# A change to a kernel

A Trainium2 kernel in raw Bass. Each change is traced through the code before it is run; then its result is given, and at the end why.

## The inputs

From the reference program:

~~~python
kernel_name = 'mk_xattn_ffn_d2_seqx_r4_1d6c0f'
~~~

The reference program's inputs, by name, type and shape:

~~~text
x: float32 [16, 128, 256]
ctx_1024: float32 [16, 128, 256]
fside_Bx16xSxS2_0: float32 [16, 16, 128, 128]
fside_SxS2_0: float32 [128, 128]
mask_BxS2_bf0: bool [16, 128]
mask_SxS2_bk0: bool [128, 128]
L0_xattn_Wq: float32 [256, 256]
L0_xattn_bq: float32 [256]
L0_xattn_Wk: float32 [256, 256]
L0_xattn_bk: float32 [256]
L0_xattn_Wv: float32 [256, 256]
L0_xattn_bv: float32 [256]
L0_xattn_Wo: float32 [256, 256]
L0_xattn_bo: float32 [256]
L0_ffn_gate_w: float32 [14, 256]
L0_ffn_w1: float32 [14, 256, 512]
L0_ffn_b1: float32 [14, 512]
L0_ffn_w2: float32 [14, 512, 256]
L0_ffn_b2: float32 [14, 256]
L1_xattn_Wq: float32 [256, 256]
L1_xattn_Wk: float32 [256, 256]
L1_xattn_Wv: float32 [256, 256]
L1_xattn_Wo: float32 [256, 256]
L1_ffn_Wfc_s: float32 [256, 1024]
L1_ffn_bfc_s: float32 [1024]
L1_ffn_Wproj_s: float32 [1024, 256]
L1_ffn_bproj_s: float32 [256]
L1_ffn_Wr: float32 [256, 8]
L1_ffn_Wfc: float32 [8, 256, 1024]
L1_ffn_bfc: float32 [8, 1024]
L1_ffn_Wproj: float32 [8, 1024, 256]
L1_ffn_bproj: float32 [8, 256]
~~~

## The kernel

This version passes the check below. Parts that the changes do not touch are left out, as marked.

~~~python
from contextlib import ExitStack
import concourse.bass as bass
from concourse import mybir
F32 = mybir.dt.float32
I32 = mybir.dt.int32
U32 = mybir.dt.uint32
U8 = mybir.dt.uint8
ALU = mybir.AluOpType
ACT = mybir.ActivationFunctionType
AX = mybir.AxisListType
P = 128
B = 16
D = 256
DC = D // P
H = 16
HD = D // H
HG = 4
NG = H // HG
VW = 2 * HD
BIG = 3.0e38
ROUND = 1.5 * 2.0 ** 23
EPS = 1e-5
TOPK = 2
PIECE = 512
# ... lines 25 to 30 stand in the diff
STORE_ORDER = (0, 1, 10, 2, 11, 3, 4, 12, 5, 13, 6, 7, 14, 8, 9, 15)
def max_slots(experts):
    return (TOPK * B * P + experts * (P - 1)) // P
class Moe:
    def __init__(self, layer, experts, hidden, w1, w2, b2, act):
        self.layer, self.E, self.F, self.w1, self.w2, self.b2, self.act = layer, experts, hidden, w1, w2, b2, act
        self.FC = hidden // P
# ... lines 38 to 40 left out
def build(nc, a, out):
    with ExitStack() as top:
        top.enter_context(nc.allow_non_contiguous_dma(reason="small tables of the router"))
        names, phase_sems = [0], []
        def sem(name):
            names[0] += 1
            phase_sems.append(nc.alloc_semaphore(f"{name}_{names[0]}"))
            return phase_sems[-1]
# ... lines 49 to 59 left out
        c["X"] = sb("X", [P, B, D])
        c["Hn"] = sb("Hn", [P, B, D])
        c["mhalf"] = sb("mhalf", [P, B])
        c["LG1"] = sb("LG1", [P, B, 8])
        c["ident"] = sb("ident", [P, P])
        c["before"] = sb("before", [P, P])
        c["ones"] = sb("ones", [P, P])
        c["vecT1"] = sb("vecT1", [P, 72])
# ... lines 68 to 78 left out
        with ExitStack() as keep:
# ... lines 80 to 101 left out
            shared = shared_weights(nc, alloc(top, "right"), moe1)
            attention1(nc, sem, alloc, a, c, routing, shared, moe1)
# ... lines 104 to 107 left out
        shared_expert(nc, sem, alloc, c, moe1, routing, weights, shared)
        end_phase()
        experts(nc, sem, alloc, c, moe1, routing, weights, shared, out)
        end_phase()
def attention0(nc, sem, alloc, a, c, weights, moe):
    E = moe.E
    with ExitStack() as stack:
        sb = alloc(stack)
        two, groups = range(2), range(NG)
# ... lines 117 to 122 left out
        U = sb("U", [P, H, P])
# ... lines 124 to 148 left out
        bank = [stack.enter_context(nc.psum_tensor(f"attn0_bank{i}", [P, 512], F32)) for i in range(8)]
        S, TE, O, IN, Y = bank[0:4], bank[4], bank[5], bank[6], bank[7]
        K, HT = S[0], S[1]
        w_bank = [TE, S[2], O, O, S[2], S[3], S[2], S[3]]
        table0, table1 = Y, S[0]
# ... lines 154 to 166 left out
        mn_ready, e_ready, et_done, eT_ready, o_done = (
            [sem(f"{name}{g}") for g in groups] for name in ("mn_ready", "e_ready", "et_done", "eT_ready", "o_done"))
# ... lines 169 to 172 left out
        ve_ready, rs_ready, nm_ready, h_ready = sem("ve_ready"), sem("rs_ready"), sem("nm_ready"), sem("h_ready")
# ... lines 174 to 185 left out
        def scores_of(h):
            return S[(h % 8) // 2][:, (2 * (h // 8) + h % 2) * P:(2 * (h // 8) + h % 2 + 1) * P]
        def group_of(b):
            return next(g for g, (first, last) in enumerate(LN_GROUPS) if first <= b < last)
        @block.sync
        def _(sp):
            def load_x(g):
                some = slice(*LN_GROUPS[g])
                sp.dma_start(c["X"][:, some], a["x"].rearrange("b t d -> t b d")[:, some]).then_inc(x_loaded[g], 16)
# ... lines 195 to 209 left out
            def store_h(b):
                sp.wait_ge(h_ready, b + 1)
                sp.dma_start(token_rows(c["hn"], b), c["Hn"][:, b]).then_inc(c["hn_stored"][0], 16)
# ... lines 213 to 227 left out
            for b in range(2, B):
                sp.wait_ge(in_done, b - 1)
                load_ctx(b)
                for half in two:
                    sp.wait_ge(mn_ready[2 * half + 1], b - 1)
# ... lines 233 to 238 left out
            for half in two:
                sp.wait_ge(mn_ready[2 * half + 1], B - 1)
# ... lines 241 to 245 left out
        def _(pool):
# ... lines 247 to 256 left out
                pool.tensor_scalar(xn[b % 2][:], c["X"][:, b], c["rstd"][:, b:b + 1], c["nmr"][:, b:b + 1],
                                   ALU.mult, ALU.add).then_inc(xn_ready, 1)
            def add_bo(b):
# ... lines 260 to 262 left out
                pool.tensor_tensor(c["X"][:, b], c["X"][:, b], c["bo"][:], ALU.add).then_inc(xb_ready, 1)
            def bias(b, half):
# ... lines 265 to 269 left out
            def layer_norm(b):
# ... lines 271 to 277 left out
                pool.tensor_scalar(c["Hn"][:, b], c["X"][:, b], rs[:], nm[:], ALU.mult, ALU.add).then_inc(h_ready, 1)
# ... lines 279 to 318 left out
        def _(pe):
            def turn_w(m):
# ... lines 321 to 323 left out
                elif m in (4, 5):
                    pe.wait_ge(mn_ready[3], B)
# ... lines 326 to 339 left out
            def turn_vec1():
                pe.wait_ge(late_loaded, 16 * 4)
                pe.wait_ge(mn_ready[2], B)
                pe.transpose(table1[:, 0:72], vec1[:], c["ident"][0:72, 0:72]).then_inc(vec1_turned, 1)
# ... lines 344 to 366 left out
            def project_k(b):
                if b == 0:
                    pe.wait_ge(w_ready, 2)
                else:
                    pe.wait_ge(mn_ready[0], b)
                    pe.wait_ge(mn_ready[2], b)
# ... lines 373 to 388 left out
            def scores(b):
# ... lines 390 to 392 left out
                if b >= 1:
                    pe.wait_ge(mn_ready[1], b)
                    pe.wait_ge(mn_ready[3], b)
# ... lines 396 to 403 left out
            def turn_e(b, g):
                pe.wait_ge(e_ready[g], b + 1)
                if g >= 1:
                    pe.wait_ge(eT_ready[g - 1], b + 1)
                elif b >= 1:
                    pe.wait_ge(eT_ready[3], b)
# ... lines 410 to 412 left out
            def outputs(b, g):
# ... lines 414 to 419 left out
                pe.wait_ge(eT_ready[g], b + 1)
# ... lines 421 to 443 left out
            def turn_h(b):
                pe.wait_ge(h_ready, b + 1)
                if has(b + 3):
                    pe.wait_ge(mn_ready[0], b + 4)
                    pe.wait_ge(mn_ready[2], b + 4)
# ... lines 449 to 513 left out
        def _(act):
# ... lines 515 to 526 left out
            def in_out(b):
# ... lines 528 to 530 left out
                act.activation(xcT[b % 2][:].rearrange("p c t -> p (c t)"), IN[:], ACT.Copy).then_inc(xcT_ready, 1)
            def q_out(b):
# ... lines 533 to 537 left out
                for ch in range(DC):
                    last = act.activation(qT[b % 2][:, ch], IN[:, ch * P:(ch + 1) * P], ACT.Identity,
                                          bias=c["bqs"][:, ch:ch + 1], scale=scale)
                last.then_inc(q_ready, 1)
            def exps(b, g):
                act.wait_ge(mn_ready[g], b + 1)
# ... lines 544 to 548 left out
            def et_out(b, g):
# ... lines 550 to 552 left out
                act.activation(ET[:, HG * g:HG * g + HG].rearrange("p h t -> p (h t)"), TE[:], ACT.Copy
                               ).then_inc(eT_ready[g], 1)
# ... lines 555 to 586 left out
        def _(dve):
            def ln_scales(g):
                first, end = LN_GROUPS[g]
# ... lines 590 to 599 left out
                dve.tensor_scalar(c["nmr"][:, first:end], c["MV"][:, first:end, 1], EPS, None, ALU.add).then_inc(var_ready, 1)
            def mask(first, end, step):
# ... lines 602 to 604 left out
                dve.tensor_tensor(amb[:, some], amb[:, some], bcast(amh[:].rearrange("p (o s) -> p o s", o=1), [P, end - first, P]),
                                  ALU.add).then_inc(amb_ready, 1)
            def tables():
                dve.wait_ge(made, 3)
                dve.tensor_reduce(c["side"][:], c["hmask"][:].rearrange("p (r j) -> p j r", j=2), AX.X, ALU.add
# ... lines 610 to 614 left out
            def second_mask():
# ... lines 616 to 619 left out
                dve.tensor_reduce(c["rowany"][:], m1f[:], AX.X, ALU.max)
            def vec1_out():
                dve.wait_ge(vec1_turned, 1)
                dve.tensor_copy(c["vecT1"][:], table1[:, 0:72])
# ... lines 624 to 636 left out
            def v_out(b):
# ... lines 638 to 643 left out
                dve.tensor_tensor(vaug[b % 2][:, :, 0:HD], Y[:, 0:D].rearrange("p (h d) -> p h d", d=HD),
                                  c["bv"][:].rearrange("p (h d) -> p h d", d=HD), ALU.add).then_inc(v_ready, 1)
            def minima(b, g):
# ... lines 647 to 650 left out
                for h in range(HG * g, HG * g + HG):
                    last = dve.tensor_tensor_reduce(U[:, h], scores_of(h), fs[b % 2][:, h],
                                                    -twice, BIG, ALU.add, ALU.min, mn[b % 2][:, h:h + 1])
                last.then_inc(mn_ready[g], 1)
            def et_out(b):
# ... lines 656 to 659 left out
                dve.tensor_copy(ET[:, HG * g:HG * g + HG].rearrange("p h t -> p (h t)"), TE[:]).then_inc(eT_ready[g], 1)
# ... lines 661 to 675 left out
            def turned(b):
# ... lines 677 to 679 left out
                dve.tensor_copy(onT[:].rearrange("p c t -> p (c t)"), Y[:, 0:D]).then_inc(onT_ready, 1)
            def residual(b):
                dve.wait_ge(wo_done, b + 1)
                dve.wait_ge(xb_ready, b + 1)
                dve.tensor_tensor(c["X"][:, b], c["X"][:, b], Y[:, 0:D], ALU.add).then_inc(x_ready, 1)
            def stats(b):
                dve.wait_ge(x_ready, b + 1)
                dve.bn_stats(st[:], c["X"][:, b]).then_inc(st_ready, 1)
                dve.wait_ge(st_ready, b + 1)
                if b >= 2:
                    dve.wait_ge(h_ready, b - 1)
                dve.bn_aggr(mv[b % 2][:], st[:]).then_inc(mv_ready, 1)
            def logits_out(b):
                dve.wait_ge(lg_done, b + 1)
                dve.tensor_copy(LG[:, b], IN[:, 0:E]).then_inc(lg_ready, 1)
# ... lines 695 to 737 left out
def attention1(nc, sem, alloc, a, c, routing, shared, moe):
    E = moe.E
    with ExitStack() as stack:
        sb = alloc(stack)
        two, groups = range(2), range(NG)
# ... lines 743 to 749 left out
        U = sb("U", [P, H, P])
# ... lines 751 to 759 left out
        mv, mva = ([sb(f"{name}{i}", [P, 2]) for i in two] for name in ("mv", "mva"))
        ve, vea = sb("ve", [P, 1]), sb("vea", [P, 1])
        rs, rsa = sb("rs", [P, 1]), sb("rsa", [P, 1])
        nm, nma = sb("nm", [P, 1]), sb("nma", [P, 1])
# ... lines 764 to 769 stand in the diff
        k_loaded, v_loaded = [sem(f"k_loaded{i}") for i in two], [sem(f"v_loaded{i}") for i in two]
        kzero_ready, vones_ready, v_ready = sem("kzero_ready"), sem("vones_ready"), sem("v_ready")
        y_got = [sem(f"y_got{i}") for i in range(4)]
        y1_ready, y12_ready, clip_ready, xadd_ready = sem("y1_ready"), sem("y12_ready"), sem("clip_ready"), sem("xadd_ready")
        sta_ready, mva_ready = sem("sta_ready"), sem("mva_ready")
# ... lines 775 to 780 stand in the diff
        rz_ready, on_ready = sem("rz_ready"), sem("on_ready")
        onT_done, onT_ready, wo_done = sem("onT_done"), sem("onT_ready"), sem("wo_done")
        x_ready, st_ready, mv_ready = sem("x_ready"), sem("st_ready"), sem("mv_ready")
        ve_ready, rs_ready, nm_ready, h_ready = sem("ve_ready"), sem("rs_ready"), sem("nm_ready"), sem("h_ready")
# ... lines 785 to 789 left out
        def scores_of(h):
            return S[(h % 8) // 2][:, (2 * (h // 8) + h % 2) * P:(2 * (h // 8) + h % 2 + 1) * P]
        @block.sync
        def _(sp):
# ... lines 794 to 797 left out
            def store_h(b):
                sp.wait_ge(h_ready, b + 1)
                sp.dma_start(token_rows(c["hn"], b), c["Hn"][:, b]).then_inc(c["hn_stored"][1], 16)
# ... lines 801 to 805 left out
            for b in range(B):
# ... lines 807 to 820 left out
                if b == 3:
                    load_shared(sp, a, shared)
# ... lines 823 to 825 left out
        def _(pool):
            def normed(b):
# ... lines 828 to 836 left out
                pool.tensor_scalar(xn[b % 2][:], c["X"][:, b], rsa[:], nma[:], ALU.mult, ALU.add).then_inc(xn_ready, 1)
            def layer_norm(b):
# ... lines 839 to 845 left out
                pool.tensor_scalar(c["Hn"][:, b], c["X"][:, b], rs[:], nm[:], ALU.mult, ALU.add).then_inc(h_ready, 1)
            def add_moe(b):
# ... lines 848 to 851 left out
                pool.tensor_tensor(c["X"][:, b], c["X"][:, b], y1, ALU.add).then_inc(xadd_ready, 1)
# ... lines 853 to 874 left out
        def _(pe):
            def bring(b):
# ... lines 877 to 881 left out
                for i in range(DC):
                    last = pe.transpose(IN[:, i * P:(i + 1) * P], xn[b % 2][:, i * P:(i + 1) * P], c["ident"][:])
                last.then_inc(in_done, 1)
            def project_q(b):
                pe.wait_ge(xT_ready, b + 1)
                for co in range(DC):
                    for ci in range(DC):
                        last = pe.matmul(IN[:, co * P:(co + 1) * P], wq[:, ci, co * P:(co + 1) * P], xT[b % 2][:, ci],
                                         start=(ci == 0), stop=(ci == DC - 1))
                last.then_inc(q_done, 1)
            def scores(b):
# ... lines 893 to 895 left out
                if b >= 1:
                    for g in groups:
                        pe.wait_ge(mn_ready[g], b)
                for ch in range(DC):
                    for r in range(4):
                        rows = slice(32 * r, 32 * r + 32)
                        last = pe.matmul(S[r][:, ch * 2 * P:(ch + 1) * 2 * P], qT[par][rows, ch],
                                         kside[par][rows, ch].rearrange("p j s -> p (j s)"), start=True, stop=True)
                last.then_inc(s_done, 1)
            def turn_e(b, g):
                pe.wait_ge(e_ready[g], b + 1)
                if g >= 1:
                    pe.wait_ge(eT_ready[g - 1], b + 1)
                elif b >= 1:
                    pe.wait_ge(eT_ready[3], b)
                for j in range(HG):
                    last = pe.transpose(TE[:, j * P:(j + 1) * P], E_[:, HG * g + j], c["ident"][:])
                last.then_inc(et_done[g], 1)
            def outputs(b, g):
# ... lines 915 to 918 left out
                pe.wait_ge(eT_ready[g], b + 1)
# ... lines 920 to 923 left out
            def turn_back(b):
                pe.wait_ge(oT_ready, b + 1)
                for g in groups:
                    last = pe.transpose(O[:, g * P:(g + 1) * P], oT[:, g], c["ident"][:])
                last.then_inc(ob_done, 1)
            def turn_out(b):
# ... lines 930 to 934 left out
                for i in range(DC):
                    last = pe.transpose(Y[:, i * P:(i + 1) * P], on[:, i * P:(i + 1) * P], c["ident"][:])
                last.then_inc(onT_done, 1)
            def project_out(b):
                pe.wait_ge(onT_ready, b + 1)
                for ci in range(DC):
                    last = pe.matmul(Y[:, 0:D], onT[:, ci], wo[:, ci], start=(ci == 0), stop=(ci == DC - 1))
                last.then_inc(wo_done, 1)
            def turn_h(b):
                pe.wait_ge(h_ready, b + 1)
                if has(b + 3):
                    pe.wait_ge(q_ready, b + 4)
                else:
                    pe.wait_ge(hT_ready, b)
# ... lines 949 to 954 stand in the diff
                    pe.wait_ge(x_ready, b + 2)
                else:
                    pe.wait_ge(lg_ready, b)
                for i in range(DC):
                    last = pe.matmul(Y[:, 0:E], hT[:, i], wr[:, i], start=(i == 0), stop=(i == DC - 1))
                last.then_inc(lg_done, 1)
# ... lines 961 to 974 stand in the diff
                    bring(b + 1)
                if has(b - 1):
                    for g in groups:
                        outputs(b - 1, g)
                if has(b):
# ... lines 980 to 989 stand in the diff
        def _(act):
            act.activation(warm[:], c["mhalf"][:, 0:1], ACT.Exp)
            def in_out(b):
                act.wait_ge(in_done, b + 1)
                if b >= 2:
                    act.wait_ge(q_done, b - 1)
                act.activation(xT[b % 2][:].rearrange("p c t -> p (c t)"), IN[:, 0:D], ACT.Copy).then_inc(xT_ready, 1)
            def q_out(b):
# ... lines 998 to 1000 left out
                act.activation(qT[b % 2][:].rearrange("p c t -> p (c t)"), IN[:, 0:D], ACT.Copy, scale=scale
                               ).then_inc(q_ready, 1)
            def exps(b, g):
                act.wait_ge(mn_ready[g], b + 1)
                if b >= 1:
                    act.wait_ge(et_done[g], b)
                for h in range(HG * g, HG * g + HG):
                    last = act.activation(E_[:, h], U[:, h], ACT.Exp, bias=mn[b % 2][:, h:h + 1], scale=-1.0)
                last.then_inc(e_ready[g], 1)
            def et_out(b, g):
# ... lines 1011 to 1013 left out
                act.activation(ET[:, HG * g:HG * g + HG].rearrange("p h t -> p (h t)"), TE[:], ACT.Copy
                               ).then_inc(eT_ready[g], 1)
            def turned(b):
                act.wait_ge(onT_done, b + 1)
                if b >= 1:
                    act.wait_ge(wo_done, b)
                act.activation(onT[:].rearrange("p c t -> p (c t)"), Y[:, 0:D], ACT.Copy).then_inc(onT_ready, 1)
            def h_out(b):
                act.wait_ge(hT_done, b + 1)
# ... lines 1023 to 1028 stand in the diff
                    exps(b - 1, 2)
                if has(b):
                    q_out(b)
                if has(b - 1):
                    et_out(b - 1, 1)
# ... lines 1034 to 1043 stand in the diff
                if has(b + 1):
                    in_out(b + 1)
        @block.vector
        def _(dve):
            def combine(b):
                y1, y2 = y[b % 4][:, 0], y[b % 4][:, 1]
                dve.wait_ge(y_got[b % 4], 16 * (b // 4) + 16)
                dve.scalar_tensor_tensor(y1, y1, routing["w12"][:, b, 0:1], c["Hn"][:, b], ALU.mult, ALU.add
# ... lines 1052 to 1055 left out
            def stats_ahead(b):
                dve.wait_ge(xadd_ready, b + 1)
                dve.bn_stats(sta[:], c["X"][:, b]).then_inc(sta_ready, 1)
# ... lines 1059 to 1062 left out
            def minima(b, g):
# ... lines 1064 to 1066 left out
                for h in range(HG * g, HG * g + HG):
                    last = dve.tensor_tensor_reduce(U[:, h], scores_of(h), c["M1"][:],
                                                    -1.0, BIG, ALU.add, ALU.min, mn[b % 2][:, h:h + 1])
                last.then_inc(mn_ready[g], 1)
            def et_out(b):
# ... lines 1072 to 1075 left out
                dve.tensor_copy(ET[:, HG * g:HG * g + HG].rearrange("p h t -> p (h t)"), TE[:]).then_inc(eT_ready[g], 1)
# ... lines 1077 to 1091 left out
            def residual(b):
                dve.wait_ge(wo_done, b + 1)
                dve.scalar_tensor_tensor(c["X"][:, b], Y[:, 0:D], c["rowany"][:, 0:1], c["X"][:, b], ALU.mult, ALU.add
                                         ).then_inc(x_ready, 1)
            def stats(b):
                dve.wait_ge(x_ready, b + 1)
                dve.bn_stats(st[:], c["X"][:, b]).then_inc(st_ready, 1)
                dve.wait_ge(st_ready, b + 1)
                if b >= 2:
                    dve.wait_ge(h_ready, b - 1)
                dve.bn_aggr(mv[b % 2][:], st[:]).then_inc(mv_ready, 1)
            def logits_out(b):
                dve.wait_ge(lg_done, b + 1)
                dve.tensor_copy(LG[:, b], Y[:, 0:E]).then_inc(lg_ready, 1)
            for b in range(-3, B + 3):
                if has(b - 1):
                    o_out(b - 1)
                if has(b - 3):
# ... lines 1110 to 1115 stand in the diff
                    divide(b - 1)
                if has(b + 2):
                    stats_ahead(b + 2)
                if has(b + 1):
# ... lines 1120 to 1122 left out
                    residual(b - 1)
                if has(b):
                    et_out(b)
                if has(b - 1):
# ... lines 1127 to 1132 stand in the diff
    return not isinstance(b, int) or b >= n
def upto(b, n):
    return not isinstance(b, int) or b <= n
def paired(eng, n, step, first=2):
    turns = (n - first - 2) // 2
    for i in range(first):
        step(i, i % 2, i // 2)
    with eng.Fori(0, turns) as i:
        step(i * 2 + first, 0, i + first // 2)
        step(i * 2 + first + 1, 1, i + first // 2)
    for i in range(first + 2 * turns, n):
# ... lines 1144 to 1151 left out
def shared_weights(nc, keep, moe):
    return {
        "w1": keep("w1_shared", [P, DC, moe.F]),
        "w2": keep("w2_shared", [P, moe.FC, D]),
        "bias": keep("bias_shared", [P, D]),
        "loaded": nc.alloc_semaphore("shared_loaded"),
    }
def load_shared(sp, a, shared):
    sp.dma_start(shared["w1"][:], a["L1_ffn_Wfc_s"].rearrange("(c p) f -> p c f", p=P)).then_inc(shared["loaded"], 16)
    sp.dma_start(shared["w2"][:], a["L1_ffn_Wproj_s"].rearrange("(c p) d -> p c d", p=P)).then_inc(shared["loaded"], 16)
    sp.dma_start(shared["bias"][:], bcast(a["L1_ffn_bproj_s"].rearrange("(o d) -> o d", o=1), [P, D])
                 ).then_inc(shared["loaded"], 16)
def expert_w2(nc, keep, moe):
    return {
        "w2": keep("w2", [P, moe.E * moe.FC * D]),
        "b2": keep("b2", [P, moe.E * D]),
        "rows": keep("rows", [P, 2, D]),
        "rows_loaded": [nc.alloc_semaphore(f"rows_loaded{moe.layer}_{i}") for i in range(2)],
        "loaded": nc.alloc_semaphore(f"weights_loaded{moe.layer}"),
        "b2_loaded": nc.alloc_semaphore(f"b2_loaded{moe.layer}"),
    }
def expert_w1(keep, moe, weights):
    weights["w1"] = keep("w1", [P, moe.E * DC * moe.F])
def load_w2(sp, moe, weights, e):
    sp.dma_start(weights["w2"][:, bass.ds(e * (moe.FC * D), moe.FC * D)].rearrange("p (c d) -> p c d", d=D),
                 moe.w2[e].rearrange("(c p) d -> p c d", p=P)).then_inc(weights["loaded"], 16)
def load_w1(sp, moe, weights, e):
    sp.dma_start(weights["w1"][:, e * DC * moe.F:(e + 1) * DC * moe.F].rearrange("p (c f) -> p c f", c=DC),
                 moe.w1[e].rearrange("(c p) f -> p c f", p=P)).then_inc(weights["loaded"], 16)
# ... lines 1181 to 1183 left out
def route_buffers(sb, moe, weights):
    E, S = moe.E, moe.slots
    spare = weights["rows"][:].rearrange("p i d -> p (i d)") if S * (E - 1) <= 2 * D else sb("cmp", [P, S * (E - 1)])[:]
    return {
        "cmp": spare[:, 0:S * (E - 1)].rearrange("p (s e) -> p s e", s=S),
# ... lines 1189 to 1192 left out
        "nslot": sb("nslot", [P, E]), "first": sb("first", [P, E]), "base": sb("base", [P, E]),
        "pos": sb("pos", [P, B, E]), "rowf": sb("rowf", [P, TOPK, B]),
        "expf": sb("expf", [P, S]),
        "iota_e": sb("iota_e", [P, E]), "iota_b": sb("iota_b", [P, B]), "iota_s": sb("iota_s", [P, S]),
        "iota_p": sb("iota_p", [P, P]), "first_row": sb("first_row", [P, S]), "code": sb("code", [P, TOPK, B]),
        "pad_row": sb("pad_row", [P, S]), "place": sb("place", [P, TOPK, B]), "start": sb("start", [P, TOPK, B]),
        "row": sb("row", [P, S]), "late": sb("late", [P, S]), "pad": sb("pad", [P, S]),
    }
def route_counters(pool, r, iotas_ready):
    E, S = r["iota_e"].shape[1], r["iota_s"].shape[1]
    pool.iota(r["iota_e"][:], [[1, E]], base=0, channel_multiplier=0, allow_small_or_imprecise_dtypes=True)
    pool.iota(r["iota_b"][:], [[P, B]], base=0, channel_multiplier=0, allow_small_or_imprecise_dtypes=True)
    pool.iota(r["iota_s"][:], [[1, S]], base=0, channel_multiplier=0, allow_small_or_imprecise_dtypes=True
              ).then_inc(iotas_ready, 1)
    pool.iota(r["iota_p"][:], [[1, P]], base=0, channel_multiplier=0, allow_small_or_imprecise_dtypes=True)
    pool.iota(r["first_row"][:], [[P, S]], base=0, channel_multiplier=0, allow_small_or_imprecise_dtypes=True)
    pool.iota(r["code"][:], [[B * P, TOPK], [P, B]], base=1, channel_multiplier=1, allow_small_or_imprecise_dtypes=True)
    pool.iota(r["pad_row"][:], [[P, S]], base=TOPK * B * P, channel_multiplier=1, allow_small_or_imprecise_dtypes=True
              ).then_inc(iotas_ready, 1)
def route_ranks(pe, c, moe, r, R, both_ready, ranks_done):
    BE = B * moe.E
# ... lines 1214 to 1217 left out
def route_slots(dve, c, moe, routing, r, R, step, iotas_ready, diff_ready, e2_ready, both_ready, ranks_done, start_ready):
    E, S, BE = moe.E, moe.slots, B * moe.E
    two = range(TOPK)
    LG, w12, full = c[f"LG{moe.layer}"], routing["w12"], [P, B, E]
    top8, ix8, ixf, hot, both, diff, e2, den, tmp = (
        r[k] for k in ("top8", "ix8", "ixf", "hot", "both", "diff", "e2", "den", "tmp"))
    cnt, pre, over, nslot, first, base, pos, rowf, cmp, expf = (
        r[k] for k in ("cnt", "pre", "over", "nslot", "first", "base", "pos", "rowf", "cmp", "expf"))
# ... lines 1226 to 1232 left out
        last = dve.max(top8[:, b], LG[:, b])
# ... lines 1234 to 1236 left out
        last = dve.max_index(ix8[:, b], top8[:, b], LG[:, b])
# ... lines 1238 to 1242 left out
        last = dve.tensor_tensor(hot[j][:], ie, bcast(ixf[:, :, j:j + 1], full), ALU.is_equal)
# ... lines 1244 to 1250 left out
    dve.memset(first[:, 0:1], 0.0)
# ... lines 1252 to 1260 left out
    link(dve.tensor_reduce(nslot[:], over[:], AX.X, ALU.add))
    link(dve.tensor_copy(first[:, 1:E], nslot[:, 0:E - 1]))
    begin, spare, d = first, base, 1
# ... lines 1264 to 1271 left out
    for j in two:
        link(dve.tensor_tensor(tmp[:], pos[:], hot[j][:], ALU.mult))
        link(dve.tensor_reduce(rowf[:, j], tmp[:], AX.X, ALU.add))
# ... lines 1275 to 1278 left out
    link(dve.tensor_tensor(cmp, bcast(iota_s[:].rearrange("p (s o) -> p s o", o=1), [P, S, E - 1]),
                           bcast(begin[:, 1:E].rearrange("p (o e) -> p o e", o=1), [P, S, E - 1]), ALU.is_ge))
    link(dve.tensor_reduce(expf[:], cmp, AX.X, ALU.add))
# ... lines 1282 to 1299 left out
        last = dve.tensor_scalar(to[:, i], r["first_row"][:], r["start"][:, j, b + i:b + i + 1],
                                  r["code"][:, j, b + i:b + i + 1], ALU.is_equal, ALU.mult)
    last.then_inc(slot_ready, 1)
def invert_places(pe, r, n, T, place_ready, slot_ready, inverted):
# ... lines 1304 to 1306 left out
    for i in range(size):
        last = pe.matmul(T, r["is_place"][n % ring][:, i], r["in_slot"][n % ring][:, i],
                         start=(n == 0 and i == 0), stop=(n == TOPK * B // size - 1 and i == size - 1))
    last.then_inc(inverted, 1)
def slot_rows(dve, routing, r, T, inverted, made):
    dve.wait_ge(inverted, len(place_chunks(r)))
    dve.tensor_scalar(r["row"][:], T, 1.0, 0.0, ALU.subtract, ALU.max)
    dve.tensor_scalar(r["late"][:], T, B * P + 0.5, float(B * P), ALU.is_gt, ALU.mult)
    dve.tensor_scalar(r["pad"][:], T, 0.5, None, ALU.is_lt).then_inc(made, 1)
# ... lines 1316 to 1331 left out
def route_and_project(nc, sem, alloc, a, c, moe, routing, weights):
    with ExitStack() as stack:
# ... lines 1334 to 1341 left out
        bank = [stack.enter_context(nc.psum_tensor(f"route{moe.layer}_bank{i}", [P, 512], F32)) for i in range(5)]
        R, C, KV = bank[0], bank[1:3], bank[3:5]
        wk, wv = c["WT"][:, 5], c["WT"][:, 6]
        T = R[:, 2 * B * moe.E:2 * B * moe.E + moe.slots]
# ... lines 1346 to 1389 left out
        def _(pe):
            def turn(b):
# ... lines 1392 to 1394 left out
                for i in range(DC):
                    last = pe.transpose(C[b % 2][:, i * P:(i + 1) * P], ctx_sb[b % 4][:, i * P:(i + 1) * P], c["ident"][:])
# ... lines 1397 to 1411 left out
            for b in range(B):
# ... lines 1413 to 1417 left out
                if 9 <= b < 9 + len(place_chunks(r)) // 2:
                    for n in (2 * (b - 9), 2 * (b - 9) + 1):
                        invert_places(pe, r, n, T, place_ready, slot_ready, inverted)
# ... lines 1421 to 1425 left out
        def _(dve):
            route_slots(dve, c, moe, routing, r, R, step, iotas_ready, diff_ready, e2_ready, both_ready, ranks_done,
                        start_ready)
            for n in range(len(place_chunks(r))):
                mark_places(dve, r, n, start_ready, place_ready, inverted)
# ... lines 1431 to 1437 stand in the diff
        two = range(2)
        xT = [sb(f"xT{i}", [P, DC, P]) for i in two]
        hid = [sb(f"hid{i}", [P, FC, P]) for i in two]
        warm = sb("warm", [P, 1])
# ... lines 1442 to 1446 left out
        bank = [stack.enter_context(nc.psum_tensor(f"shared_bank{i}", [P, 512], F32)) for i in range(8)]
        T, R, HB, Y = bank[0], bank[1], bank[2:6], bank[6:8]
# ... lines 1449 to 1452 left out
        bias_added = sem("bias_added")
        xT_done, xT_ready = sem("xT_done"), sem("xT_ready")
        hid_done, hid_ready = sem("hid_done"), sem("hid_ready")
        y_done, y_added = sem("y_done"), sem("y_added")
# ... lines 1457 to 1464 left out
        def _(pool):
            route_counters(pool, r, iotas_ready)
            pool.wait_ge(shared["loaded"], 16 * 3)
            for b in range(B):
                pool.tensor_tensor(c["X"][:, b], c["X"][:, b], shared["bias"][:], ALU.add).then_inc(bias_added, 1)
            gather_first(pool, c, routing, moe, weights, made)
        @block.tensor
        def _(pe):
            def turn(n):
# ... lines 1474 to 1480 stand in the diff
                for f in range(FC):
                    if FC * n + f >= 4:
                        pe.wait_ge(hid_ready, FC * n + f - 3)
                    for i in range(DC):
                        last = pe.matmul(HB[f % 4][:, 0:P], w1[:, i, f * P:(f + 1) * P], xT[n % 2][:, i],
                                         start=(i == 0), stop=(i == DC - 1))
                    last.then_inc(hid_done, 1)
            def down(n):
                if n >= 2:
                    pe.wait_ge(y_added, n - 1)
                for f in range(FC):
                    pe.wait_ge(hid_ready, FC * n + f + 1)
                    last = pe.matmul(Y[n % 2][:, 0:D], hid[n % 2][:, f], w2[:, f], start=(f == 0), stop=(f == FC - 1))
# ... lines 1494 to 1496 left out
            pe.wait_ge(shared["loaded"], 16 * 3)
            up(0)
            for n in range(N):
                if n + 1 < N:
# ... lines 1501 to 1503 left out
                if n + 2 < N:
# ... lines 1505 to 1510 left out
        def _(act):
            def in_out(n):
                act.wait_ge(xT_done, n + 1)
                if n >= 2:
                    act.wait_ge(hid_done, FC * (n - 1))
                act.activation(xT[n % 2][:].rearrange("p c t -> p (c t)"), T[:, 0:D], ACT.Copy).then_inc(xT_ready, 1)
            def tile(n):
                if n >= 2:
                    act.wait_ge(y_done, n - 1)
                for f in range(FC):
                    act.wait_ge(hid_done, FC * n + f + 1)
                    act.activation(hid[n % 2][:, f], HB[f % 4][:, 0:P], moe.act, bias=c["vecT1"][:, 64 + f:65 + f]
                                   ).then_inc(hid_ready, 1)
# ... lines 1524 to 1529 left out
            for n in range(1, N):
                tile(n)
                if n + 1 < N:
                    in_out(n + 1)
        @block.vector
# ... lines 1535 to 1542 stand in the diff
                if 2 <= n < 10:
                    for i in range(4 * (n - 2), 4 * (n - 1)):
                        mark_places(dve, r, i, start_ready, place_ready, inverted)
                        mark_slots(dve, r, i, slot_ready)
# ... lines 1547 to 1549 left out
def experts(nc, sem, alloc, c, moe, routing, weights, shared=None, out=None):
    FC, E, n_slots = moe.FC, moe.E, moe.slots
    n_all = n_slots if out is None else n_slots + B - SHARED_FIRST
    CF = PIECE // P
    NP = moe.F // PIECE
    with ExitStack() as stack:
# ... lines 1556 to 1560 left out
        if moe.layer == 0:
            hid = [sb(f"hid{i}", [P, FC, P])[:] for i in two]
        else:
            hid = [c["Hn"][:, FC // DC * i:FC // DC * (i + 1)].rearrange("p b (c t) -> p (b c) t", t=P) for i in two]
        warm = sb("warm", [P, 1])
        yb = [sb(f"yb{i}", [P, D]) for i in two]
        bank = [stack.enter_context(nc.psum_tensor(f"experts{moe.layer}_bank{i}", [P, 512], F32)) for i in range(8)]
        T, HB, Y = bank[0:2], bank[2:6], bank[6:8]
# ... lines 1569 to 1572 left out
        hid_ready = sem("hid_ready")
# ... lines 1574 to 1576 left out
        if out is not None:
            yt = [weights["w1"][:, b * TOPK * D:(b + 1) * TOPK * D].rearrange("p (j d) -> p j d", j=TOPK) for b in range(B)]
# ... lines 1579 to 1582 left out
        def tile_of(n):
            return SHARED_FIRST + n - n_slots
        @block.sync
        def _(sp):
            if out is not None:
# ... lines 1588 to 1591 left out
                for b in STORE_ORDER:
# ... lines 1593 to 1596 left out
                    sp.dma_start(out[b], c["X"][:, b]).then_inc(stored, 16)
                sp.wait_ge(stored, 16 * B)
        @block.gpsimd
        def _(pool):
# ... lines 1601 to 1617 left out
            else:
                for b in range(ON_DVE, B):
                    if b >= SHARED_FIRST:
                        pool.wait_ge(y_ready, n_slots + b - SHARED_FIRST + 1)
                    for j in two:
# ... lines 1623 to 1625 left out
                        pool.tensor_tensor(c["X"][:, b], c["X"][:, b], yt[b][:, j], ALU.add
                                           ).then_inc(part_added if j == 1 else part_step, 1)
        @block.tensor
        def _(pe):
            def turn(n, par, k):
# ... lines 1631 to 1633 left out
                for i in range(DC):
                    last = pe.transpose(T[par][:, i * P:(i + 1) * P], rows[par][:, i * P:(i + 1) * P], c["ident"][:])
                last.then_inc(xT_done, 1)
            def turn_tile(n, par):
                pe.wait_ge(xT_ready, n - 1)
                for i in range(DC):
                    last = pe.transpose(T[par][:, i * P:(i + 1) * P], c["Hn"][:, tile_of(n), i * P:(i + 1) * P], c["ident"][:])
                last.then_inc(xT_done, 1)
            def up_tile(n, par):
                pe.wait_ge(xT_ready, n + 1)
                for f in range(FC):
                    pe.wait_ge(hid_ready, FC * n + f - 3)
                    for i in range(DC):
                        last = pe.matmul(HB[f % 4][:, 0:P], shared["w1"][:, i, f * P:(f + 1) * P], xT[par][:, i],
                                         start=(i == 0), stop=(i == DC - 1))
                    last.then_inc(hid_done, 1)
            def down_tile(n, par):
                pe.wait_ge(y_ready, n - 1)
                for f in range(FC):
                    pe.wait_ge(hid_ready, FC * n + f + 1)
                    last = pe.matmul(Y[par][:, 0:D], hid[par][:, f], shared["w2"][:, f], start=(f == 0), stop=(f == FC - 1))
# ... lines 1655 to 1657 left out
            def up(n, par, k):
                pe.wait_ge(xT_ready, n + 1)
                for f in range(FC):
# ... lines 1661 to 1663 left out
                    if after(n, 1) or f >= 4:
                        pe.wait_ge(hid_ready, FC * n + f - 3)
# ... lines 1666 to 1669 left out
            def down(n, par, k):
# ... lines 1671 to 1673 left out
                for f in range(FC):
                    pe.wait_ge(hid_ready, FC * n + f + 1)
                    last = pe.matmul(Y[par][:, 0:D], hid[par][:, f],
                                     weights["w2"][:, bass.ds(e * (FC * D) + f * D, D)],
                                     start=(f == 0), stop=(f == FC - 1))
# ... lines 1679 to 1694 left out
            pe.wait_ge(weights["loaded"], 32 * E)
# ... lines 1696 to 1700 left out
        def _(act):
            act.activation(warm[:], c["mhalf"][:, 0:1], moe.act)
            def slot(n, par, k):
# ... lines 1704 to 1706 left out
                for f in range(FC):
                    if moe.layer == 0:
                        bias = c["vecT0"][:, bass.ds(e * FC + (4 + f), 1)]
                    else:
                        bias = c["vecT1"][:, bass.ds(e * FC + f, 1)]
                    act.wait_ge(hid_done, FC * n + f + 1)
                    act.activation(hid[par][:, f], HB[f % 4][:, 0:P], moe.act, bias=bias).then_inc(hid_ready, 1)
            paired(act, n_slots, slot)
            for n in range(n_slots, n_all):
                act.wait_ge(y_done, n - 1)
                for f in range(FC):
                    act.wait_ge(hid_done, FC * n + f + 1)
                    act.activation(hid[n % 2][:, f], HB[f % 4][:, 0:P], moe.act, bias=c["vecT1"][:, 64 + f:65 + f]
                                   ).then_inc(hid_ready, 1)
# ... lines 1721 to 1727 left out
        def _(dve):
            def in_out(n, par):
                dve.wait_ge(xT_done, n + 1)
                if after(n, 2):
                    dve.wait_ge(hid_done, FC * (n - 1))
                dve.tensor_copy(xT[par][:].rearrange("p c t -> p (c t)"), T[par][:, 0:D]).then_inc(xT_ready, 1)
            def bring_w1(n, par):
                e = dve.value_load(routing["expert"][0:1, at(n)], min_val=0, max_val=E - 1)
                for q in range(NP):
                    if after(n, 2) or NP * n + q >= 2:
                        dve.wait_ge(hid_done, n * FC + CF * (q - 1))
# ... lines 1739 to 1754 left out
            dve.wait_ge(weights["loaded"], 32 * E)
# ... lines 1756 to 1758 left out
            def add_tile(n):
                dve.wait_ge(y_done, n + 1)
                dve.tensor_tensor(c["X"][:, tile_of(n)], c["X"][:, tile_of(n)], Y[n % 2][:, 0:D], ALU.add).then_inc(y_ready, 1)
            def add_routed(b):
                dve.wait_ge(yt_got[b], 16)
                dve.scalar_tensor_tensor(c["X"][:, b], yt[b][:, 0], routing["w12"][:, b, 0:1], c["X"][:, b], ALU.mult, ALU.add
                                         ).then_inc(routed_step, 1)
                dve.wait_ge(routed_step, b + 1)
                dve.scalar_tensor_tensor(c["X"][:, b], yt[b][:, 1], routing["w12"][:, b, 1:2], c["X"][:, b], ALU.mult, ALU.add
                                         ).then_inc(routed_added, 1)
# ... lines 1769 to 1795 left out
~~~

## The check

Each version is built for the chip and then run in the instruction-level simulator with its race detector on. The run must end, and the outputs must be finite and agree with the reference within bounds. A version can fail by a data race, a semaphore race, a deadlock, NaN or inf, wrong values, a read of memory that it has not written, or a refusal by the build. The simulator fills memory that was never written with NaN and refuses most reads of bytes that still belong to an earlier tile. The race detector takes semaphore waits and drains, with what follows from them, as order. Queue order serves between TensorE's matmuls and transposes, except in the row-tile case below; on another engine it does not order a compute instruction's write after an earlier compute instruction's read, whatever the distance. It also counts as data races, when nothing orders them, two engines on one PSUM bank and 32-partition quadrant, reads included; two matmuls from different row tiles of one tiling mode into one bank and quadrant; and two Pool instructions in which different Q7 cores both read or both write the same 16 partitions, the cores being counted from each operand's start partition. A wait on an engine's compute instruction covers its earlier compute instructions. Most reads of SBUF or PSUM bytes last written under another tensor's name are refused, padding included.

## Change 1, to the kernel above

~~~diff
--- before.py
+++ after.py
@@ -25,6 +25,7 @@
 SHARED_FIRST = 14
 CHUNK = 4
 AHEAD = 4
+SHARED_EARLY = 1
 LN_GROUPS = ((0, 1), (1, 4), (4, 8), (8, 12), (12, 16))
 ON_DVE = 10
 LOAD_ORDER = (0, 10, 1, 2, 11, 3, 4, 12, 5, 6, 13, 7, 14, 8, 9, 15)
@@ -764,6 +765,8 @@
         hT = sb("hT", [P, DC, P])
         bank = [stack.enter_context(nc.psum_tensor(f"attn1_bank{i}", [P, 512], F32)) for i in range(8)]
         S, TE, O, IN, Y = bank[0:4], bank[4], bank[5], bank[6], bank[7]
+        FC = moe.FC
+        hx, hid = y[0][:, 0].rearrange("p (c t) -> p c t", c=DC), U[:, 0:FC]
         wq, wo = c["WT"][:, 4], c["WT"][:, 7]
         scale = HD ** -0.5
         LG, wr = c["LG1"], c["gT1"]
@@ -775,6 +778,8 @@
         vea_ready, rsa_ready, nma_ready, xn_ready = sem("vea_ready"), sem("rsa_ready"), sem("nma_ready"), sem("xn_ready")
         in_done, xT_ready, q_done, q_ready = sem("in_done"), sem("xT_ready"), sem("q_done"), sem("q_ready")
         s_done = sem("s_done")
+        hx_done, hx_ready, up_done, hid_ready, down_done = (
+            sem("hx_done"), sem("hx_ready"), sem("up_done"), sem("hid_ready"), sem("down_done"))
         mn_ready, e_ready, et_done, eT_ready, o_done = (
             [sem(f"{name}{g}") for g in groups] for name in ("mn_ready", "e_ready", "et_done", "eT_ready", "o_done"))
         oT_ready, ob_done = sem("oT_ready"), sem("ob_done")
@@ -949,6 +954,30 @@
                 for i in range(DC):
                     last = pe.transpose(IN[:, i * P:(i + 1) * P], c["Hn"][:, b, i * P:(i + 1) * P], c["ident"][:])
                 last.then_inc(hT_done, 1)
+            def turn_shared():
+                pe.wait_ge(h_ready, 1)
+                for i in range(DC):
+                    last = pe.transpose(IN[:, D + i * P:D + (i + 1) * P], c["Hn"][:, 0, i * P:(i + 1) * P], c["ident"][:])
+                last.then_inc(hx_done, 1)
+            def up_shared(first, end):
+                if first == 0:
+                    pe.wait_ge(hx_ready, 1)
+                    pe.wait_ge(shared["loaded"], 16 * 3)
+                    pe.wait_ge(mn_ready[1], B)
+                    pe.wait_ge(mn_ready[3], B)
+                for f in range(first, end):
+                    for i in range(DC):
+                        last = pe.matmul(S[2 + f // 4][:, f % 4 * P:(f % 4 + 1) * P], shared["w1"][:, i, f * P:(f + 1) * P],
+                                         hx[:, i], start=(i == 0), stop=(i == DC - 1))
+                    last.then_inc(up_done, 1)
+            def down_shared(first, end):
+                if first == 0:
+                    pe.wait_ge(eT_ready[3], B)
+                for f in range(first, end):
+                    pe.wait_ge(hid_ready, f + 1)
+                    last = pe.matmul(TE[:, 0:D], hid[:, f], shared["w2"][:, f], start=(f == 0), stop=(f == FC - 1))
+                if end == FC:
+                    last.then_inc(down_done, 1)
             def logits(b):
                 pe.wait_ge(hT_ready, b + 1)
                 if has(b + 1):
@@ -961,14 +990,22 @@
             for b in range(-1, B + 3):
                 if has(b):
                     scores(b)
+                if b == B:
+                    up_shared(0, 2)
+                if b == B + 1:
+                    up_shared(3, 5)
                 if has(b - 2):
                     turn_out(b - 2)
                 if has(b - 3):
                     turn_h(b - 3)
+                if b == B + 2:
+                    down_shared(4, 6)
                 if has(b - 1):
                     turn_e(b - 1, 2)
                 if has(b - 2):
                     project_out(b - 2)
+                if b == B + 1:
+                    up_shared(5, 7)
                 if has(b - 1):
                     turn_e(b - 1, 3)
                 if has(b + 1):
@@ -980,10 +1017,19 @@
                     turn_e(b, 0)
                 if has(b - 3):
                     logits(b - 3)
+                if b == B:
+                    up_shared(2, 3)
+                if b == B + 1:
+                    up_shared(7, FC)
+                    down_shared(0, 4)
+                if b == B + 2:
+                    down_shared(6, FC)
                 if has(b + 1):
                     project_q(b + 1)
                 if has(b):
                     turn_e(b, 1)
+                if b == B - 1:
+                    turn_shared()
                 if has(b - 1):
                     turn_back(b - 1)
         @block.scalar
@@ -1023,6 +1069,11 @@
                 if b >= 1:
                     act.wait_ge(lg_done, b)
                 act.activation(hT[:].rearrange("p c t -> p (c t)"), IN[:, 0:D], ACT.Copy).then_inc(hT_ready, 1)
+            def gelu(first, end):
+                for f in range(first, end):
+                    act.wait_ge(up_done, f + 1)
+                    act.activation(hid[:, f], S[2 + f // 4][:, f % 4 * P:(f % 4 + 1) * P], moe.act,
+                                   bias=c["vecT1"][:, 64 + f:65 + f]).then_inc(hid_ready, 1)
             for b in range(-1, B + 3):
                 if has(b - 1):
                     et_out(b - 1, 0)
@@ -1034,10 +1085,16 @@
                     exps(b - 1, 3)
                 if has(b - 2):
                     turned(b - 2)
+                if b == B + 1:
+                    gelu(3, 5)
                 if has(b - 3):
                     h_out(b - 3)
+                if b == B + 1:
+                    gelu(5, FC)
                 if has(b - 1):
                     et_out(b - 1, 2)
+                if b == B:
+                    gelu(0, 3)
                 if has(b):
                     exps(b, 0)
                     exps(b, 1)
@@ -1110,6 +1167,9 @@
                     logits_out(b - 3)
                 if has(b):
                     minima(b, 3)
+                if b == B - 1:
+                    dve.wait_ge(hx_done, 1)
+                    dve.tensor_copy(hx.rearrange("p c t -> p (c t)"), IN[:, D:2 * D]).then_inc(hx_ready, 1)
                 if has(b + 3):
                     combine(b + 3)
                 if has(b - 1):
@@ -1127,6 +1187,8 @@
                     stats(b - 1)
                 if has(b + 1):
                     minima(b + 1, 2)
+            dve.wait_ge(down_done, 1)
+            dve.tensor_tensor(c["X"][:, 0], c["X"][:, 0], TE[:, 0:D], ALU.add)
 def at(b):
     return slice(b, b + 1) if isinstance(b, int) else bass.ds(b, 1)
 def after(b, n):
@@ -1431,7 +1493,7 @@
                 mark_slots(dve, r, n, slot_ready)
             slot_rows(dve, routing, r, T, inverted, made)
 def shared_expert(nc, sem, alloc, c, moe, routing, weights, shared):
-    FC, N = moe.FC, SHARED_FIRST
+    FC, N, S0 = moe.FC, SHARED_FIRST - SHARED_EARLY, SHARED_EARLY
     w1, w2 = shared["w1"], shared["w2"]
     with ExitStack() as stack:
         sb = alloc(stack)
@@ -1474,7 +1536,7 @@
                 if n >= 1:
                     pe.wait_ge(xT_ready, n)
                 for i in range(DC):
-                    last = pe.transpose(T[:, i * P:(i + 1) * P], c["Hn"][:, n, i * P:(i + 1) * P], c["ident"][:])
+                    last = pe.transpose(T[:, i * P:(i + 1) * P], c["Hn"][:, S0 + n, i * P:(i + 1) * P], c["ident"][:])
                 last.then_inc(xT_done, 1)
             def up(n):
                 pe.wait_ge(xT_ready, n + 1)
@@ -1535,8 +1597,8 @@
         def _(dve):
             def add_shared(n):
                 dve.wait_ge(y_done, n + 1)
-                dve.wait_ge(bias_added, n + 1)
-                dve.tensor_tensor(c["X"][:, n], c["X"][:, n], Y[n % 2][:, 0:D], ALU.add).then_inc(y_added, 1)
+                dve.wait_ge(bias_added, S0 + n + 1)
+                dve.tensor_tensor(c["X"][:, S0 + n], c["X"][:, S0 + n], Y[n % 2][:, 0:D], ALU.add).then_inc(y_added, 1)
             route_slots(dve, c, moe, routing, r, R, step, iotas_ready, diff_ready, e2_ready, both_ready, ranks_done,
                         start_ready)
             for n in range(N):
~~~

### Trace

1. The diff, hunk by hunk.
- Adds `SHARED_EARLY = 1`.
- In `attention1`: `hx` aliases `y[0][:, 0]` as [P, 2, 128]; `hid` aliases `U[:, 0:FC]`.
- New semaphores `hx_done`, `hx_ready`, `up_done`, `hid_ready`, `down_done`.
- New TensorE helpers: `turn_shared` (`Hn[:, 0]` into `IN[:, 256:512]`, bank 6), `up_shared` (into `S[2 + f // 4]`, banks 2 and 3), `down_shared` (accumulates into `TE[:, 0:D]`, bank 4).
- TensorE loop: the helpers are called at b = 15, 16, 17, 18.
- ScalarE: `gelu` reads `S[2 + f // 4]`, writes `hid[:, f]`; called at b = 16 and 17.
- VectorE at b = 15: copies `IN[:, D:2 * D]` into `hx`; after the loop it adds `TE[:, 0:D]` into `X[:, 0]`.
- `shared_expert`: N becomes 13 and tile indices shift by 1.

2. FC. The bias columns `64 + f` of `vecT1` [P, 72] give FC = 8. So f = 0..3 go to `S[2]` at columns 0, 128, 256, 384, and f = 4..7 go to `S[3]`. Every output spans 128 partitions, that is all four quadrants of its bank. `U[:, 0:8]` fits in H = 16. All new operands are fp32, TensorE writes only PSUM, and no GpSimd instruction touches PSUM.

3. Bank `IN` at `turn_shared`. On TensorE at b = 15 the order is `turn_h(12)`, `logits(12)`, `turn_e(15, 1)`, `turn_shared`. The latest readers of `IN` are `q_out(15)` and `h_out(12)` on ScalarE. `turn_h(12)` waits `q_ready >= 16`, which covers `q_out(15)`. `logits(12)` waits `hT_ready >= 13`, which covers `h_out(12)`. The source `Hn[:, 0]` is covered by `h_ready >= 1`. The write is ordered after both readers.

4. The VectorE copy out of `IN`. It waits `hx_done >= 1`. The next TensorE write to `IN` is `turn_h(13)` at b = 16, and `up_shared(0, 2)` stands before it with `pe.wait_ge(hx_ready, 1)`. `h_out(13)` follows `hT_done >= 14`, so it comes after the copy too. The destination `y[0]` was last used for tile 12: `combine(12)` on VectorE at b = 9, and `add_moe(12)` on GpSimd, which `stats_ahead(12)` covers through `xadd_ready >= 13` at b = 10. The write uses the same tensor name. No conflict on this bank.

5. Can the new waits form a cycle? The VectorE wait on `hx_done` sits at b = 15 after `minima(15, 3)`. `turn_shared` follows `turn_e(15, 1)`, which needs `e_ready[1] >= 16` and `eT_ready[0] >= 16`. On ScalarE, `et_out(15, 0)` opens the trip b = 16 and increments `eT_ready[0]`, so the question is what ScalarE needs to finish trip 15. It needs `mn_ready[0]` and `mn_ready[1]` at 16 for `exps(15, 0)` and `exps(15, 1)`. The calls of `minima` for groups 0 and 1 are in lines left out. The VectorE `et_out(b)` is also called late in trip b, with its group index left out; if it serves group 0, `eT_ready[0] >= 16` comes only after the new wait.

6. Resolving which group VectorE serves. The printed ScalarE calls are `et_out(b - 1, 0)`, `et_out(b - 1, 1)` and `et_out(b - 1, 2)`, which leaves group 3 for VectorE. But TensorE issues `turn_e(b, 3)` in trip b + 1, and the printed VectorE call is `et_out(b)` under `has(b)`. `minima(b + 1, 2)` closes VectorE trip b, while TensorE issues `scores(b + 1)` in trip b + 1, so the VectorE index lags: VectorE trip b runs beside TensorE trip b + 1. VectorE trip 15 opens with `o_out(14)` and `logits_out(12)`, which need `outputs(14, g)` and `logits(12)` of TensorE trip 15, both before `turn_shared`. ScalarE `et_out(15, 0)` needs only `et_done[0]` from `turn_e(15, 0)`, also earlier. The placement of `minima(15, 0)` and `minima(15, 1)` is left out, so the printed lines show no cycle.

7. First writes of `up_shared` over the scores. `scores_of(h)` puts heads 4, 5, 12, 13 in `S[2]` and heads 6, 7, 14, 15 in `S[3]`, that is groups 1 and 3. The waits `mn_ready[1] >= 16` and `mn_ready[3] >= 16` cover those VectorE reads. The weights are covered by `shared["loaded"] >= 48`. This closes the write after the score reads.

8. ScalarE reads of `S[2]` against later TensorE writes of `S[2]`. TensorE order: f = 0, 1 at the top of b = 16; f = 2 late in b = 16; f = 3, 4 at the top of b = 17; f = 5, 6; f = 7. ScalarE runs `gelu(0, 3)` in trip 16, after `et_out(15, 2)`.
- `gelu` f = 0 waits `up_done >= 1` only, then reads `S[2][:, 0:128]`.
- The matmuls for f = 1 into `S[2][:, 128:256]` increment `up_done` to 2. ScalarE reaches `gelu` only after `et_out(15, 2)`, which follows `turn_e(15, 2)`, issued after f = 1. The wait itself is left out; with it, f = 1 is ordered before the read.
- f = 2 writes `S[2][:, 256:384]`. It is issued after `turn_e(15, 3)`, `outputs(15, g)` and `logits(13)`. Does any of these wait on ScalarE progress past `gelu` f = 0? `turn_e(15, 3)` waits `e_ready[3]` and `eT_ready[2] >= 16`; `exps(15, 3)` and `et_out(15, 2)` both precede `gelu(0, 3)`. `logits(13)` waits `hT_ready >= 14` from `h_out(13)`, also earlier, and `x_ready >= 15`. `outputs` waits `eT_ready[g]`, none from a ScalarE instruction after `gelu`.
- `up_shared` has no wait on `hid_ready`, and for `first != 0` no wait at all.

So the reads for f = 0 and f = 1 and the write for f = 2 are unordered. The Trainium skill, page "PSUM — Partial Sum Buffer", states that two engines on one bank and quadrant collide even at disjoint columns, and that guards must go by bank, not by address. The check counts this pair as a data race.

9. The same pattern repeats. f = 3 at the top of b = 17 writes `S[2][:, 384:512]` right after `turn_back(15)`, unordered against `gelu` f = 2, which waits `up_done >= 3` and can start at once. On `S[3]`, `gelu(3, 5)` reads f = 4 after `turned(15)`, while f = 5, 6 are issued after `project_out(15)`, which waits only `onT_ready >= 16` from `turned(15)`. That pair is unordered and adjacent in time. `gelu` f = 5, 6 meet f = 7 likewise.

10. `hid` over `U`. `gelu` writes `U[:, 0:8]`, last read by `exps(15, 0)` and `exps(15, 1)` on ScalarE. `up_done` follows `turn_e(15, 1)`, which waited `e_ready[1] >= 16`, and that covers both.

11. `TE`. `down_shared` waits `eT_ready[3] >= 16`, and the chain in `turn_e` covers groups 0 to 2. `start=(f == 0)` opens one group, and no transpose enters `TE` afterwards. The final add waits `down_done`; the last reader of `X[:, 0]` was `layer_norm(0)`, covered by the `h_ready` waits in `stats`.

12. `shared_expert`. Tiles 1 to 13 are handled with `bias_added >= n + 2`; the bias still reaches all 16 tiles. With N = 13 the range `2 <= n < 10` remains inside the loop. The values add up.

13. Weighing. The arithmetic is complete, and no cycle follows from the printed lines, though the placement of `minima` for groups 0 and 1 is unseen. The unguarded pairs of TensorE writes and ScalarE reads on banks 2 and 3 lack order on every schedule, first at f = 2 against `gelu` f = 0 and 1. The forecast is a data race, a PSUM bank conflict.

Verdict before the run: it fails with a data race (chance of passing: 7 in 100).

### Result

The version failed with a data race.

~~~text
PsumBankConflict: PSUM bank conflict (core 0): PE WRITE(attn1_bank2) and the earlier Activation READ(attn1_bank2) both use PSUM bank 2, partitions 0-31, and nothing orders them: the earlier instruction is Activation instruction #965 and engine PE is only synchronized with Activation instructions through #963.
Prior Instruction I-8910 : ACT Activation wait:S[up_done_309]>=2 out=[dt.float32@U_258_set+128:[[2048, 128], [1, 128]]] in=[dt.float32@attn1_bank2_set+128:[[512, 128], [1, 128]], dt.float32@vecT1_8_set+65:[[72, 128], [1, 1]], 1, 0] func=ActivationFunctionType.Gelu_apprx_tanh  update:S[hid_ready_310]++1
Current Instruction I-8149 :  PE Matmult out=[dt.float32@attn1_bank2_set+256:[[512, 128], [1, 128]]] in=[dt.float32@y0_242_set:[[512, 128], [1, 128]], dt.float32@w1_shared_239_set+256:[[2048, 128], [1, 128]]] start_tensor_calc=True stop_tensor_calc=False tile_size=(128, 128) tile_position=(0, 0) 
~~~

## Trying a fix

Step 8 found it: Activation #965 is `gelu` f = 1 and PE writes f = 2 into `attn1_bank2`. Step 9's pairs, and f = 6 against `gelu` f = 5, need `hid_ready >= f`. f = 1 and f = 4 must not wait, or the order cycles.

~~~diff
--- before.py
+++ after.py
@@ -967,4 +967,6 @@
                     pe.wait_ge(mn_ready[3], B)
                 for f in range(first, end):
+                    if f >= 2 and f % 4:
+                        pe.wait_ge(hid_ready, f)
                     for i in range(DC):
                         last = pe.matmul(S[2 + f // 4][:, f % 4 * P:(f % 4 + 1) * P], shared["w1"][:, i, f * P:(f + 1) * P],
~~~

Each wait covers the `gelu` reads of the bank about to be written. The awaited `gelu` calls need only `up_done` counts and TensorE work already issued, such as `turn_e(15, 2)` before f = 2 and `turn_h(14)` before f = 6, so no cycle should form. The remaining risk is a later fault hidden so far, in the accumulation in `TE`, the final add or the left-out loops of `shared_expert` with N = 13. Passing is likely. Chance of passing: 84 in 100.

The patched version passed the check.

The run confirms the `hid_ready` waits without a deadlock (not run on a chip). The patch cures the fault, giving up the overlap of those matmuls with `gelu` reads. The failing run shows the need of the wait before f = 2 only; for f = 3, 5, 6 and 7 it is read from the code, parts of which are left out. No wait was tested alone. "need only `up_done` counts and TensorE work" is false: `exps(15, 3)` waits `mn_ready[3]` from VectorE.

## Why change 1 failed

The rule comes from the message and from the Trainium skill, page "PSUM — Partial Sum Buffer": two engines on one bank and quadrant need an order, even at disjoint columns. Before the change, `scores` waited for every `mn_ready[g]` before writing the score banks again. The page reports a collision error and wrong reads, so a run on a chip is exposed to both when the two overlap (not run).

The trace in hindsight. Step 8 decided it. Step 9 missed a pair, f = 6 against the `gelu` read of f = 5, which the try added; its own pairs were not reached in the failing run.

Steps 5 and 6 rested on left-out calls of `minima` for groups 0 and 1 and on an inferred group for the VectorE `et_out`; the patched version ended, so no cycle forms at the `hx_done` wait. Step 6's "needs only `et_done[0]`" is not shown either, as the waits of the ScalarE `et_out` are left out. Step 8 assumed the left-out wait in `et_out` and the left-out lines of `outputs`. The failing run agrees with the second. Step 4 leaned on left-out lines of `add_moe`; the patched version keeps that copy and passed.

To carry over. When matmul outputs are packed side by side in one PSUM bank and another engine reads each chunk as soon as it is done, check that every later matmul into the same bank and 32-partition quadrant is ordered either before or after each read of the chunks already released, by a wait on a semaphore or by a chain of other waits. The same holds for any two engines on one bank and quadrant, reads included. Disjoint columns give no safety; different banks or quadrants do.
